# A change to a kernel

A Trainium2 kernel in Tile for eight cores. Each change is traced through the code before it is run; then its result is given, and at the end why.

## The inputs

From the reference program:

~~~python
kernel_name = 'mk_seq_postln_d1_jaxref_r4_0efc3c'
_drawn_inputs = setup_float32
def setup_float32(seed: int=0):
    np.random.seed(seed)
    _w = jnp.asarray
    def _L0_attn_setup():
        import jax, jax.numpy as jnp
        import numpy as np
        key = jax.random.key(0)
        ks = jax.random.split(key, 6)
        B, T, D, N = (8, 1024, 256, 16)
        s = 0.02
        return {'x': jax.random.normal(ks[0], (B, T, D), jnp.float32), 'Wd': jax.random.normal(ks[1], (D, D), jnp.float32) * s, 'bd': jnp.zeros((D,), jnp.float32), 'Wb': jax.random.normal(ks[2], (D, N), jnp.float32) * s, 'bb': jnp.zeros((N,), jnp.float32), 'Wc': jax.random.normal(ks[3], (D, N), jnp.float32) * s, 'bc': jnp.zeros((N,), jnp.float32), 'Wo': jax.random.normal(ks[4], (D, D), jnp.float32) * s, 'bo': jnp.zeros((D,), jnp.float32), 'A': jax.random.normal(ks[5], (D, N), jnp.float32) * 0.01}
    _L0_attn_in = _L0_attn_setup()
    def _L0_ffn_setup():
        import jax, jax.numpy as jnp
        import numpy as np
        B, S, H, I, E = (2, 1024, 256, 128, 8)
        key = jax.random.key(0)
        ks = jax.random.split(key, 5)
        scale_h = 1.0 / np.sqrt(H)
        scale_i = 1.0 / np.sqrt(I)
        return {'hidden_states': jax.random.normal(ks[0], (B, S, H), dtype=jnp.float32), 'gate_w': jax.random.normal(ks[1], (E, H), dtype=jnp.float32) * scale_h, 'w_gate': jax.random.normal(ks[2], (E, I, H), dtype=jnp.float32) * scale_h, 'w_up': jax.random.normal(ks[3], (E, I, H), dtype=jnp.float32) * scale_h, 'w_down': jax.random.normal(ks[4], (E, H, I), dtype=jnp.float32) * scale_i}
    _L0_ffn_in = _L0_ffn_setup()
    _d = {'L0_attn_x': _L0_attn_in['x'], 'L0_attn_Wd': _L0_attn_in['Wd'], 'L0_attn_bd': _L0_attn_in['bd'], 'L0_attn_Wb': _L0_attn_in['Wb'], 'L0_attn_bb': _L0_attn_in['bb'], 'L0_attn_Wc': _L0_attn_in['Wc'], 'L0_attn_bc': _L0_attn_in['bc'], 'L0_attn_Wo': _L0_attn_in['Wo'], 'L0_attn_bo': _L0_attn_in['bo'], 'L0_attn_A': _L0_attn_in['A'], 'L0_ffn_gate_w': _L0_ffn_in['gate_w'], 'L0_ffn_w_gate': _L0_ffn_in['w_gate'], 'L0_ffn_w_up': _L0_ffn_in['w_up'], 'L0_ffn_w_down': _L0_ffn_in['w_down']}
    _x0 = _d['L0_attn_x']
    _d['L0_attn_x'] = jax.random.normal(jax.random.fold_in(jax.random.key(0), 1), (4, 1024, 256), dtype=_x0.dtype)
    del _x0
    return _d
def setup_float32(seed=0):
    import zlib
    import numpy as np
    out = dict(_drawn_inputs(seed))
    spreads = {'L0_attn_bd': (0.0, 0.1),
     'L0_attn_bb': (0.0, 0.1),
     'L0_attn_bc': (0.0, 0.1),
     'L0_attn_bo': (0.0, 0.1)}
    factors = {}
    for name, (base, spread) in spreads.items():
        noise = np.random.default_rng([zlib.crc32(name.encode()), seed]).standard_normal(out[name].shape)
        drawn = base * np.exp(spread * noise) if base else spread * noise
        out[name] = jnp.asarray(drawn.astype(out[name].dtype))
    for name, factor in factors.items():
        out[name] = (out[name] * factor).astype(out[name].dtype)
    return out
def setup_inputs():
    return {k: jnp.asarray(v).astype(jnp.bfloat16) for k, v in setup_float32(0).items()}
~~~

## The kernel

This version passes the check below.

~~~python
import math
from concourse import bass, mybir
from concourse.masks import make_identity
from concourse.libnrt import logical_to_physical_core_id, get_dma_mask_from_physical, PhysicalAddress
BF = mybir.dt.bfloat16
F32 = mybir.dt.float32
U32 = mybir.dt.uint32
ACT = mybir.ActivationFunctionType
OP = mybir.AluOpType
AX = mybir.AxisListType
ET = mybir.EngineType
T = 512
D = 256
N = 16
E = 8
I = 128
EPS = 1e-5
BIG = 1e30
L = 80
def input_shard_spec():
    return {"L0_attn_x": (("core_a", "core_b"), None, None)}
def kernel(tc, ins, outs):
    nc = tc.nc
    out = outs[0]
    x = ins["L0_attn_x"]
    Wd, bd = ins["L0_attn_Wd"], ins["L0_attn_bd"]
    Wb, bb = ins["L0_attn_Wb"], ins["L0_attn_bb"]
    Wc, bc = ins["L0_attn_Wc"], ins["L0_attn_bc"]
    Wo, bo, A = ins["L0_attn_Wo"], ins["L0_attn_bo"], ins["L0_attn_A"]
    gw = ins["L0_ffn_gate_w"]
    w_gate, w_up, w_down = ins["L0_ffn_w_gate"], ins["L0_ffn_w_up"], ins["L0_ffn_w_down"]
    def mm(o, l, r, start=True, stop=True):
        nc.tensor.matmul(o, l, r, start=start, stop=stop)
    V, S, G = nc.vector, nc.scalar, nc.gpsimd
    row = lambda h: h[:].rearrange("(a d) -> a d", a=1)
    col = lambda h: h[:].rearrange("(k p) -> p k", p=128)
    kp = lambda h: h[:, :].rearrange("(k p) d -> p k d", p=128)
    with tc.sbuf_pool(name="sb", bufs=1) as sb, tc.psum_pool(name="ps", bufs=1) as ps:
        def st(shape, dt, name):
            return sb.tile(shape, dt, name=name)
        bank = [ps.tile([128, 512], F32, name=f"bank{i}") for i in range(8)]
        xT = st([128, 2, 2 * T], BF, "xT")
        WoT = st([128, 2, D], BF, "WoT")
        x_tok = st([128, 4, D], BF, "x_tok")
        wgT = st([128, 2, E * I], BF, "wgT")
        wuT = st([128, 2, E * I], BF, "wuT")
        wdT = st([128, E * D], BF, "wdT")
        Wd_sb = st([128, 2, D], BF, "Wd_sb")
        Wo_sb = st([128, 2, D], BF, "Wo_sb")
        AW = st([128, 2, 3, 128], BF, "AW")
        gw_sb = st([E, D], BF, "gw_sb")
        bdb = st([128, 2], BF, "bdb")
        bbb = st([L, 1], BF, "bbb")
        boT = st([128, 2], BF, "boT")
        boB = st([128, D], BF, "boB")
        bcB = st([128, N], BF, "bcB")
        Wsm = st([128, 2, 32], BF, "Wsm")
        with tc.manual_schedule(engines={ET.PE, ET.DVE, ET.Activation, ET.Pool, ET.SP}):
            warm = st([128, 256], F32, "warm")
            V.memset(warm[:], 0.0)
            V.memset(bbb[:], 0.0)
            V.memset(AW[:].rearrange("p a b c -> p (a b c)").bitcast(F32), 0.0)
            H = T // 2
            nc.sync.dma_start_transpose(out=xT[:, :, 0:T], in_=x[0][0:T])
            nc.scalar.dma_start(out=Wd_sb[:], in_=kp(Wd))
            nc.sync.dma_start_transpose(out=xT[:, :, T:2 * T], in_=x[0][T:2 * T])
            nc.scalar.dma_start(out=bdb[:], in_=col(bd))
            nc.scalar.dma_start(out=Wo_sb[:], in_=kp(Wo))
            nc.sync.dma_start(out=bbb[0:N, :], in_=bb[:].rearrange("(p a) -> p a", a=1))
            nc.sync.dma_start(out=bbb[32:48, :], in_=bb[:].rearrange("(p a) -> p a", a=1))
            nc.scalar.dma_start(out=boT[:], in_=col(bo))
            pid = nc.sync.partition_id()
            nc.sync.dma_start(out=x_tok[:], in_=x[0][bass.ds((pid % 2) * T, T)].rearrange("(c p) d -> p c d", p=128))
            nc.sync.dma_start_transpose(out=wgT[:], in_=w_gate[:, :, :].rearrange("e i h -> (e i) h"))
            nc.sync.dma_start_transpose(out=wuT[:], in_=w_up[:, :, :].rearrange("e i h -> (e i) h"))
            nc.sync.dma_start_transpose(out=wdT[:].rearrange("p (o r) -> p o r", o=1), in_=w_down[:, :, :].rearrange("e h i -> (e h) i"))
            nc.gpsimd.dma_start(out=gw_sb[:], in_=gw[:, :])
            nc.gpsimd.dma_start(out=AW[:, :, 1, 0:N], in_=kp(Wb))
            nc.gpsimd.dma_start(out=AW[:, :, 0, 0:N], in_=kp(A))
            identF = st([128, 128], F32, "identF")
            make_identity(nc, identF[:])
            nc.gpsimd.dma_start(out=boB[:], in_=row(bo).to_broadcast([128, D]))
            nc.gpsimd.dma_start(out=Wsm[:, :, 0:N], in_=kp(Wc))
            nc.gpsimd.dma_start(out=bcB[:], in_=row(bc).to_broadcast([128, N]))
            rcv = [st([128, 8, n, D], BF, f"recv{i}") for i, n in enumerate((2, 1, 1, 1))]
            def ms(w):
                G.memset(rcv[w][:, 1:8].rearrange("p a b c -> p (a b c)").bitcast(F32), 0.0)
            ms(0)
            tiny = st([128, 1], F32, "tiny")
            V.memset(tiny[:], 0.0)
            tiny2 = st([128, 2], F32, "tiny2")
            S.activation(tiny2[:, 0:1], tiny[:], ACT.Softplus)
            negD = st([128, 2, 128], BF, "negD")
            V.memset(negD[:].rearrange("p a b -> p (a b)").bitcast(F32), 0.0)
            onep = st([128, 128], BF, "onep")
            V.memset(onep[:], 1.0 / 128)
            one = st([128, H], BF, "one")
            V.memset(one[:], 1.0)
            V.memset(negD[:, 0, 0:N], -1.0 / D)
            V.memset(negD[:, 1, 32:48], -1.0 / D)
            V.memset(negD[:, 1, 64:L], -1.0 / D)
            mhalf = st([128, 4], F32, "mhalf")
            V.memset(mhalf[:], -0.5)
            epsT = st([128, 1], F32, "epsT")
            V.memset(epsT[:], EPS)
            mone = st([48, 1], F32, "mone")
            V.memset(mone[:], -1.0)
            econ = st([48, 1], F32, "econ")
            V.memset(econ[:], math.e)
            warmb = warm[:].bitcast(BF)
            def dummy(n, b):
                for _ in range(n):
                    mm(bank[b][:, :], warmb[:, 0:128], warmb[:, :])
            dummy(6, 7)
            aq = [bank[0][:, 0:H], bank[3][:, 0:H]]
            for q in range(2):
                mm(aq[q], onep[:, :], one[:, :], True, False)
            flagsrc = st([48, 4], F32, "flagsrc")
            V.memset(flagsrc[:], 0.0)
            V.memset(flagsrc[0:N, 0:1], 1.0)
            V.memset(flagsrc[0:N, 3:4], 1.0)
            V.memset(flagsrc[32:48, 1:2], 1.0)
            iota8 = st([128, E], F32, "iota8")
            for e in range(E):
                V.memset(iota8[:, e:e + 1], float(e))
            init = st([L, 1], F32, "init")
            V.memset(init[:], 0.0)
            V.memset(init[64:L, :], 1.0)
            I48 = st([48, N], F32, "I48")
            V.memset(I48[:], 0.0)
            Ifs = st([128, N], F32, "Ifs")
            V.memset(Ifs[:], 0.0)
            vp = nc.vector.partition_id()
            fl = st([48, 2], F32, "fl")
            V.tensor_copy(fl[:, 0:1], flagsrc[:, bass.ds(vp % 2, 1)])
            V.tensor_copy(fl[:, 1:2], flagsrc[:, bass.ds(vp % 2 + 2, 1)])
            vown = (vp % 2) * T
            X = st([128, T], F32, "X")
            V.memset(X[:], 0.0)
            sm = bank[1]
            pb = sm[:, 192:256]
            bdT = st([128, 2], F32, "bdT")
            bbT = st([L, 1], F32, "bbT")
            gsum = st([E, 1], F32, "gsum")
            gmean = st([E, 1], F32, "gmean")
            gwc = st([E, D], F32, "gwc")
            ident = st([128, 128], BF, "ident")
            V.tensor_copy(ident[:], identF[:])
            identB = st([128, 128], BF, "identB")
            V.tensor_scalar(identB[:], identF[:], -BIG, None, op0=OP.mult)
            V.tensor_copy(I48[0:N, :], identF[0:N, 0:N])
            V.tensor_copy(I48[32:48, :], identF[32:48, 32:48])
            V.tensor_copy(bdT[:], bdb[:])
            V.tensor_reduce(gsum[:], gw_sb[:], AX.X, OP.add)
            V.tensor_copy(AW[:, :, 2, 32:48], AW[:, :, 1, 0:N])
            V.tensor_scalar(gmean[:], gsum[:], 1.0 / D, None, op0=OP.mult)
            V.tensor_copy(AW[:, :, 0, 32:48], AW[:, :, 0, 0:N])
            V.tensor_scalar(gwc[:], gw_sb[:], gmean[:], None, op0=OP.subtract)
            sp = [st([128, 2, T], BF, "sp0"), st([128, 2, T], BF, "sp1")]
            nB = st([L, T], F32, "nB")
            b1 = st([L, T], F32, "b1")
            def delta(dst, k, toks):
                for j in range(2):
                    mm(dst, Wd_sb[:, j, k * 128:(k + 1) * 128], xT[:, j, toks], j == 0, j == 1)
            def soft(src, h, k, sl):
                S.activation(sp[h][:, k, sl], src, ACT.Softplus, bias=bdT[:, k:k + 1], scale=1.0)
            qs = [slice(0, H), slice(H, T)]
            for k in range(2):
                delta(bank[4 + k][:, :], k, slice(0, T))
                soft(bank[4 + k][:, :], 0, k, slice(0, T))
            ownT = st([128, 2, T], BF, "ownT")
            Wlo = st([128, 2, 16], BF, "Wlo")
            pS = st([128, 24], F32, "pS")
            bog = pS[:, 16:24]
            ghi = Wsm[:, :, 16:24]
            pg = pb[:, 0:16].rearrange("p (k e) -> p k e", k=2)
            pw = pS[:, 0:16].rearrange("p (k e) -> p k e", k=2)
            sA = st([48, 1], F32, "sA")
            fsA = st([48, 2], F32, "fsA")
            nmA = st([48, 1], F32, "nmA")
            eA = st([48, 1], F32, "eA")
            eA1 = st([48, 1], F32, "eA1")
            IP = st([N, N], F32, "IP")
            V.tensor_scalar(bbT[:], bbb[:], -1.0, None, op0=OP.mult)
            V.tensor_copy(ownT[:], xT[:, :, bass.ds(vown, T)])
            for k in range(2):
                delta(bank[6 + k][:, :], k, slice(T, 2 * T))
            for q in qs:
                for k in range(2):
                    soft(bank[6 + k][:, q], 1, k, q)
            xb = st([128, 4, D], F32, "xb")
            def ch_xb(c):
                G.tensor_tensor(xb[:, c, :], x_tok[:, c, :], boB[:], op=OP.add)
            bq = [bank[2][:, 0:H], bank[4][:, 0:H]]
            def bmm(i):
                for h in range(2):
                    for j in range(2):
                        mm(bq[i], AW[:, j, 1 + h, :], xT[:, j, slice(h * T + i * H, h * T + i * H + H)], h == 0 and j == 0, h == 1 and j == 1)
            def amm(i):
                for h in range(2):
                    for k in range(2):
                        mm(aq[i], negD[:, h, :], sp[h][:, k, qs[i]], False, h == 1 and k == 1)
            def b_(i):
                V.scalar_tensor_tensor(b1[:, qs[i]], aq[i][0:L, :], -1.0, nB[:, qs[i]], op0=OP.add, op1=OP.mult)
            def scan(i):
                V.tensor_tensor_scan(X[0:L, qs[i]], aq[i][0:L, :], b1[:, qs[i]], init[:] if i == 0 else X[0:L, H - 1:H], OP.mult, OP.add)
            bmm(0)
            V.tensor_scalar(nB[:, qs[0]], bq[0][0:L, :], -1.0, bbT[:], op0=OP.mult, op1=OP.add)
            for k in range(2):
                mm(pb[:, 40:41], AW[:, k, 0, :], negD[:, 0, 0:1], k == 0, k == 1)
            for k in range(2):
                nc.tensor.transpose(pb[:, k * 8:8 + k * 8], gwc[:, k * 128:(k + 1) * 128], identF[0:E, 0:E])
            V.tensor_copy(nmA[:], pb[0:48, 40:41])
            V.tensor_copy(ghi, pg)
            V.tensor_tensor(Wlo[:, :, 0:8], pg, ghi, op=OP.subtract)
            G.tensor_tensor(eA[:], econ[:], nmA[:], op=OP.pow)
            G.tensor_scalar(eA1[:], eA[:], 1.0, None, op0=OP.add)
            G.tensor_tensor(sA[:], eA1[:], mone[:], op=OP.pow)
            G.tensor_scalar(fsA[:], fl[:], sA[:], None, op0=OP.mult)
            ch_xb(0)
            amm(0)
            bmm(1)
            S.activation(nB[:, qs[1]], bq[1][0:L, :], ACT.Identity, bias=bbT[:], scale=-1.0)
            b_(0)
            scan(0)
            amm(1)
            b_(1)
            scan(1)
            for o in range(2):
                for k in range(2):
                    mm(bank[6][:, o * 256 + k * 128:o * 256 + k * 128 + 128], Wo_sb[:, k, o * 128:(o + 1) * 128], ident[:])
            S.activation(WoT[:], bank[6][:, :].rearrange("p (o d) -> p o d", o=2), ACT.Identity)
            S.activation(Ifs[0:48, :], I48[:], ACT.Identity, scale=fsA[:, 0:1])
            S.activation(IP[:], I48[0:N, :], ACT.Identity, scale=fsA[0:N, 1:2])
            zv = lambda c: bank[4 + c // 2][:, (c % 2) * 256:(c % 2 + 1) * 256]
            def zmm(c):
                for j in range(2):
                    mm(zv(c), ownT[:, j, c * 128:(c + 1) * 128], Wo_sb[:, j, :], j == 0, j == 1)
            Cb = st([128, 4, N], F32, "Cb")
            lx = st([128, 4, E], F32, "lx")
            smc = bank[3][:, 256:320].rearrange("p (c f) -> p c f", c=4)
            smg = sm[:, 64:128].rearrange("p (c f) -> p c f", c=4)
            def bcast(ap, n):
                return ap.unsqueeze(1).to_broadcast([128, 4, n])
            for c in range(4):
                zmm(c)
            ch_xb(1)
            for d in range(2):
                n = 0
                for o in range(2):
                    for r in (Wsm[:, o, 16:24], Wlo[:, o, 0:8]):
                        mm(pb[:, 16 + d * 8:24 + d * 8], WoT[:, o, d * 128:(d + 1) * 128], r, n == 0, n == 3)
                        n += 1
            n = 0
            for k in range(2):
                for r in (Wsm[:, k, 16:24], Wlo[:, k, 0:8]):
                    mm(pb[:, 32:40], boT[:, k:k + 1].to_broadcast([128, 128]), r, n == 0, n == 3)
                    n += 1
            hps = [bank[2][:, 0:N]] + [bank[7][:, c * N:(c + 1) * N] for c in range(3)]
            s = st([128, 4], F32, "s")
            v = st([128, 4, D], BF, "v")
            mv = st([128, 4, 2], F32, "mv")
            rh = st([128, 4], F32, "rh")
            xsT = st([128, 4, 2, 128], BF, "xsT")
            mine = st([128, 4, D], BF, "mine")
            lg = st([128, 4, E], F32, "lg")
            mx = st([128, 4, 8], F32, "mx")
            ix = st([128, 4, 8], U32, "ix")
            ixf = st([128, 4], F32, "ixf")
            nb = st([128, 4, E], BF, "nb")
            th = st([128, 4], F32, "th")
            r = st([128, 4], F32, "r")
            nmr = st([128, 4], F32, "nmr")
            xs = st([128, 4, D], BF, "xs")
            bn = st([128, 4, 6], F32, "bn")
            vr = st([128, 4], F32, "vr")
            jk = st([128, N], F32, "jk")
            zs = st([128, 4, D], F32, "zs")
            def ch_hps(c):
                mm(hps[c], X[:, c * 128:(c + 1) * 128], Ifs[:, :])
            def ch_s(c):
                V.tensor_tensor_reduce(jk[:], hps[c], Cb[:, c, :], 1.0, 0.0, OP.mult, OP.add, s[:, c:c + 1])
            def ch_v_dve(c):
                V.scalar_tensor_tensor(v[:, c, :], zv(c), s[:, c:c + 1], xb[:, c, :], op0=OP.mult, op1=OP.add)
            def ch_zs(c):
                S.activation(zs[:, c, :], zv(c), ACT.Identity, scale=s[:, c:c + 1])
            def ch_vadd(c):
                G.tensor_tensor(v[:, c, :], zs[:, c, :], xb[:, c, :], op=OP.add)
            def ch_stat(c):
                V.bn_stats(bn[:, c, :], v[:, c, :])
                V.bn_aggr(mv[:, c, :], bn[:, c, :])
                V.tensor_scalar(vr[:, c:c + 1], mv[:, c, 1:2], 4.0, 4.0 * EPS, op0=OP.mult, op1=OP.add)
            def ch_ix(c, n=1):
                for q in range(c, c + n):
                    V.max_index(ix[:, q, :], mx[:, q, :], lg[:, q, :])
                V.tensor_copy(ixf[:, c:c + n], ix[:, c:c + n, 0])
                V.tensor_tensor(nb[:, c:c + n, :], iota8[:].unsqueeze(1).to_broadcast([128, n, E]), ixf[:, c:c + n].unsqueeze(2).to_broadcast([128, n, E]), op=OP.not_equal)
            def ch_pow(c0, n):
                G.tensor_tensor(rh[:, c0:c0 + n], vr[:, c0:c0 + n], mhalf[:, 0:n], op=OP.pow)
            def ch_tanh(c):
                S.activation(th[:, c:c + 1], mx[:, c, 0:1], ACT.Tanh, scale=rh[:, c:c + 1])
            def ch_r(c, n=1):
                V.scalar_tensor_tensor(r[:, c:c + n], th[:, c:c + n], 1.0, rh[:, c:c + n], op0=OP.add, op1=OP.mult)
            def ch_nmr(c, n):
                V.scalar_tensor_tensor(nmr[:, c:c + n], mv[:, c:c + n, 0], -1.0, r[:, c:c + n], op0=OP.mult, op1=OP.mult)
            def ch_xs(c):
                V.tensor_scalar(xs[:, c, :], v[:, c, :], mv[:, c, 0:1], r[:, c:c + 1], op0=OP.subtract, op1=OP.mult)
            def ch_xs_act(c):
                S.activation(xs[:, c, :], v[:, c, :], ACT.Identity, bias=nmr[:, c:c + 1], scale=r[:, c:c + 1])
            def ch_T(c):
                for k in range(2):
                    mm(sm[:, 256 + k * 128:384 + k * 128], xs[:, c, k * 128:(k + 1) * 128], ident[:])
            def ch_Tc(c):
                S.activation(xsT[:, c, :, :], sm[:, 256:512].rearrange("p (k t) -> p k t", k=2), ACT.Identity)
            gu_banks = [(bank[5], bank[6]), (bank[4], bank[7])]
            acc_bank = [bank[0], bank[3], bank[0], bank[3]]
            hs = {}
            def gu_g(k):
                c, g = k // 2, k % 2
                ub, gb = gu_banks[(k + 1) % 2]
                for e in range(4):
                    ee = 4 * g + e
                    oo = gb[:, e * 128:(e + 1) * 128]
                    for j in range(2):
                        mm(oo, wgT[:, j, ee * 128:(ee + 1) * 128], xsT[:, c, j, :], j == 0, False)
                    mm(oo, nb[:, c, ee:ee + 1].to_broadcast([128, 128]), identB[:], False, True)
                sg = st([128, 512], BF, f"sg{k}")
                S.activation(sg[:], gb[:, :], ACT.Silu)
                hs[k] = (st([128, 512], BF, f"h{k}"), sg, ub)
            def gu_u(k):
                c, g = k // 2, k % 2
                ub, gb = gu_banks[(k + 1) % 2]
                for e in range(4):
                    ee = 4 * g + e
                    for j in range(2):
                        mm(ub[:, e * 128:(e + 1) * 128], wuT[:, j, ee * 128:(ee + 1) * 128], xsT[:, c, j, :], j == 0, j == 1)
            def hmul(k):
                h, sg, ub = hs[k]
                V.tensor_tensor(h[:], ub[:, :], sg[:], op=OP.mult)
            def down(k):
                c, g = k // 2, k % 2
                for e in range(4):
                    ee = 4 * g + e
                    if ee == 0:
                        mm(acc_bank[c][:, 0:256], dg[:, c, :], v[:, c, :], True, False)
                    mm(acc_bank[c][:, 0:256], hs[k][0][:, e * 128:(e + 1) * 128], wdT[:, ee * 256:(ee + 1) * 256], False, ee == 7)
            dg = st([128, 4, 128], BF, "dg")
            bnf = st([128, 4, 6], F32, "bnf")
            m2 = st([128, 4, 2], F32, "m2")
            vrf = st([128, 4], F32, "vrf")
            r2 = st([128, 4], F32, "r2")
            def diag(c):
                G.tensor_scalar(dg[:, c, :], ident[:], rh[:, c:c + 1], 2.0, op0=OP.mult, op1=OP.mult)
            def ln_s(c):
                V.bn_stats(bnf[:, c, :], acc_bank[c][:, 0:256])
                V.bn_aggr(m2[:, c, :], bnf[:, c, :])
            def ln_a(c):
                ln_s(c)
                V.tensor_scalar(vrf[:, c:c + 1], m2[:, c, 1:2], EPS, None, op0=OP.add)
                G.tensor_tensor(r2[:, c:c + 1], vrf[:, c:c + 1], mhalf[:, 0:1], op=OP.pow)
            def ln_b(c):
                V.tensor_scalar(mine[:, c, :], acc_bank[c][:, 0:256], m2[:, c, 0:1], r2[:, c:c + 1], op0=OP.subtract, op1=OP.mult)
            def ln_last(c):
                ln_s(c)
                S.activation(vrf[:, c:c + 1], m2[:, c, 1:2], ACT.Sqrt, bias=epsT[:])
                V.reciprocal(r2[:, c:c + 1], vrf[:, c:c + 1])
                ln_b(c)
            S.activation(pS[:], pb[:, 16:40], ACT.Identity)
            S.activation(tiny2[:, 1:2], tiny[:], ACT.Silu)
            G.tensor_copy(Wsm[:, :, 24:32], pw)
            G.tensor_tensor(Wlo[:, :, 8:16], pw, Wsm[:, :, 24:32], op=OP.subtract)
            ch_xb(2); ch_xb(3)
            dummy(1, 6)
            V.tensor_scalar(Ifs[64:L, :], IP[:], X[0:N, T - 1:T], None, op0=OP.mult)
            for c in range(4):
                for j in range(2):
                    mm(smc[:, c, :], ownT[:, j, c * 128:(c + 1) * 128], Wsm[:, j, 0:N], j == 0, j == 1)
            V.tensor_tensor(Cb[:], smc, bcast(bcB[:], N), op=OP.add)
            ch_hps(0)
            ch_s(0); ch_v_dve(0); ch_stat(0); ch_pow(0, 1)
            ch_hps(1)
            for c in range(4):
                for j in range(2):
                    l = ownT[:, j, c * 128:(c + 1) * 128]
                    mm(smg[:, c, :], l, Wsm[:, j, 16:32], j == 0, False)
                    mm(smg[:, c, :], l, Wlo[:, j, :], False, j == 1)
            ch_hps(2); ch_hps(3)
            dummy(5, 6)
            ch_s(1); ch_zs(1); ch_vadd(1)
            V.tensor_tensor(lx[:], smg[:, :, 0:8], bcast(bog, E), op=OP.add)
            V.scalar_tensor_tensor(lg[:, 0, :], smg[:, 0, 8:16], s[:, 0:1], lx[:, 0, :], op0=OP.mult, op1=OP.add)
            V.max(mx[:, 0, :], lg[:, 0, :])
            ch_tanh(0)
            ch_ix(0)
            ch_s(2); ch_zs(2); ch_vadd(2)
            ch_r(0); ch_xs(0)
            ch_T(0); ch_Tc(0)
            ch_s(3); ch_zs(3)
            ch_stat(1); ch_pow(1, 1); diag(0); ch_vadd(3)
            V.tensor_tensor(lg[:, 1:4, :], smg[:, 1:4, 8:16], s[:, 1:4].unsqueeze(2).to_broadcast([128, 3, E]), op=OP.mult)
            V.tensor_tensor(lg[:, 1:4, :], lg[:, 1:4, :], lx[:, 1:4, :], op=OP.add)
            for c in range(1, 4):
                V.max(mx[:, c, :], lg[:, c, :])
            ch_tanh(1); diag(1)
            gu_g(0)
            gu_u(0)
            V.bn_stats(bn[:, 2, :], v[:, 2, :])
            ch_r(1); ch_xs(1)
            V.bn_aggr(mv[:, 2, :], bn[:, 2, :])
            V.tensor_scalar(vr[:, 2:3], mv[:, 2, 1:2], 4.0, 4.0 * EPS, op0=OP.mult, op1=OP.add)
            hmul(0)
            ch_ix(1, 3)
            gu_g(1); ch_T(1); ch_Tc(1); gu_u(1); down(0)
            ch_stat(3); ch_pow(2, 2)
            gu_g(2); hmul(1); ch_tanh(2); ch_tanh(3); gu_u(2); down(1)
            ch_r(2, 2); ch_nmr(2, 2); ch_xs_act(2); ch_xs_act(3)
            diag(2); diag(3)
            ms(1); ms(2); ms(3)
            gu_g(3); ch_T(2); ch_Tc(2); hmul(2); gu_u(3); ln_a(0); down(2)
        of = out[:, :, :].rearrange("a b c -> (a b) c").rearrange("(r c p) d -> p r c d", r=8, p=128)
        with tc.collective(replica_groups=[list(range(8))], shared_outs=[t[:] for t in rcv], sems=4) as cc:
            def send(w, c0, c1, p0=0, p1=128):
                sem = cc.sems[w]
                rv = rcv[w]
                for arm in tc.SwitchCoreId([ET.Pool], n=512):
                    rk = arm.logical % 8
                    base = arm.logical - rk
                    tp = logical_to_physical_core_id(base, arm.node_id_4)
                    tpa = PhysicalAddress.from_phys(tp, node_id=arm.node_id_4)
                    if rk != 0:
                        m = get_dma_mask_from_physical(arm.pa.phys, tp)
                        cc.remote_dma(rv[p0:p1, rk, :, :], mine[p0:p1, c0:c1, :], remote_sem=sem, pid=tpa.pnc, routing_id=tpa.rid, dma_engine_mask=m)
                    else:
                        cc.wait_entry_barrier(synchronizes=[rv[p0:p1, :, :, :]])
                        tot = sum(get_dma_mask_from_physical(logical_to_physical_core_id(base + k, arm.node_id_4), tp).bit_count() for k in range(1, 8))
                        cc.wait_inc(sem, tot, acquire=[rv[p0:p1, 1:8, :, :]])
                for c in range(c0, c1):
                    nc.sync.dma_start(out=of[p0:p1, 1:8, c, :], in_=rv[p0:p1, 1:8, c - c0, :])
            def own(c0, c1):
                nc.scalar.dma_start(out=of[:, 0, c0:c1, :], in_=mine[:, c0:c1, :])
            with tc.manual_schedule(engines={ET.PE, ET.DVE, ET.Activation, ET.Pool, ET.SP}):
                gu_g(4); hmul(3); gu_u(4); ln_b(0); down(3)
                gu_g(5); ch_T(3); ch_Tc(3); hmul(4); gu_u(5); ln_a(1); down(4)
                gu_g(6); hmul(5); gu_u(6); ln_b(1); send(0, 0, 2); down(5)
                gu_g(7); hmul(6); gu_u(7); ln_a(2); down(6); hmul(7); ln_b(2); send(1, 2, 3)
                down(7)
                S.activation(tiny2[:, 0:1], epsT[:], ACT.Sqrt)
                ln_last(3)
                send(2, 3, 4, 0, 64); send(3, 3, 4, 64, 128)
                own(0, 4)
~~~

## The check

Each version is built for the chip and then run in the instruction-level simulator with its race detector on. The run must end, and the outputs must be finite and agree with the reference within bounds. A version can fail by a data race, a semaphore race, a deadlock, NaN or inf, wrong values, a read of memory that it has not written, or a refusal by the build. The simulator fills memory that was never written with NaN and refuses most reads of bytes that still belong to an earlier tile. Tile gives a tile its slot at its first write; tiles of one tag take their slots in the order in which the code first writes them, while other ready work may be reordered; a deadlock over slots is found when the kernel is built.

## Change 1, to the kernel above

~~~diff
--- before.py
+++ after.py
@@ -82,10 +82,10 @@
             nc.gpsimd.dma_start(out=boB[:], in_=row(bo).to_broadcast([128, D]))
             nc.gpsimd.dma_start(out=Wsm[:, :, 0:N], in_=kp(Wc))
             nc.gpsimd.dma_start(out=bcB[:], in_=row(bc).to_broadcast([128, N]))
-            rcv = [st([128, 8, n, D], BF, f"recv{i}") for i, n in enumerate((2, 1, 1, 1))]
+            rcv = [st([128, 8, n, D], BF, f"recv{i}") for i, n in enumerate((1, 1, 1, 1))]
             def ms(w):
                 G.memset(rcv[w][:, 1:8].rearrange("p a b c -> p (a b c)").bitcast(F32), 0.0)
-            ms(0)
+            ms(0); ms(1)
             tiny = st([128, 1], F32, "tiny")
             V.memset(tiny[:], 0.0)
             tiny2 = st([128, 2], F32, "tiny2")
@@ -145,15 +145,18 @@
             gmean = st([E, 1], F32, "gmean")
             gwc = st([E, D], F32, "gwc")
             ident = st([128, 128], BF, "ident")
+            identB = st([128, 128], BF, "identB")
+            IPP = st([128, N], F32, "IPP")
+            IPX = st([128, 2, N], F32, "IPX")
+            V.tensor_copy(bdT[:], bdb[:])
+            V.memset(IPP[:], 0.0)
+            V.memset(IPX[:], 0.0)
             V.tensor_copy(ident[:], identF[:])
-            identB = st([128, 128], BF, "identB")
-            V.tensor_scalar(identB[:], identF[:], -BIG, None, op0=OP.mult)
-            V.tensor_copy(I48[0:N, :], identF[0:N, 0:N])
-            V.tensor_copy(I48[32:48, :], identF[32:48, 32:48])
-            V.tensor_copy(bdT[:], bdb[:])
             V.tensor_reduce(gsum[:], gw_sb[:], AX.X, OP.add)
             V.tensor_copy(AW[:, :, 2, 32:48], AW[:, :, 1, 0:N])
             V.tensor_scalar(gmean[:], gsum[:], 1.0 / D, None, op0=OP.mult)
+            V.tensor_copy(I48[0:N, :], identF[0:N, 0:N])
+            V.tensor_copy(I48[32:48, :], identF[32:48, 32:48])
             V.tensor_copy(AW[:, :, 0, 32:48], AW[:, :, 0, 0:N])
             V.tensor_scalar(gwc[:], gw_sb[:], gmean[:], None, op0=OP.subtract)
             sp = [st([128, 2, T], BF, "sp0"), st([128, 2, T], BF, "sp1")]
@@ -165,29 +168,33 @@
             def soft(src, h, k, sl):
                 S.activation(sp[h][:, k, sl], src, ACT.Softplus, bias=bdT[:, k:k + 1], scale=1.0)
             qs = [slice(0, H), slice(H, T)]
-            for k in range(2):
-                delta(bank[4 + k][:, :], k, slice(0, T))
-                soft(bank[4 + k][:, :], 0, k, slice(0, T))
             ownT = st([128, 2, T], BF, "ownT")
             Wlo = st([128, 2, 16], BF, "Wlo")
             pS = st([128, 24], F32, "pS")
+            pgS = st([128, 16], F32, "pgS")
             bog = pS[:, 16:24]
             ghi = Wsm[:, :, 16:24]
-            pg = pb[:, 0:16].rearrange("p (k e) -> p k e", k=2)
+            pg = pgS[:].rearrange("p (k e) -> p k e", k=2)
             pw = pS[:, 0:16].rearrange("p (k e) -> p k e", k=2)
             sA = st([48, 1], F32, "sA")
             fsA = st([48, 2], F32, "fsA")
             nmA = st([48, 1], F32, "nmA")
             eA = st([48, 1], F32, "eA")
             eA1 = st([48, 1], F32, "eA1")
-            IP = st([N, N], F32, "IP")
             V.tensor_scalar(bbT[:], bbb[:], -1.0, None, op0=OP.mult)
+            V.tensor_copy(IPP[64:L, :], identF[64:L, 64:L])
+            pcs = [(0, 0, 0), (0, 1, 0), (0, 0, 1), (1, 0, 0), (1, 1, 0), (0, 1, 1), (1, 0, 1), (1, 1, 1)]
+            def piece(i):
+                h, k, q = pcs[i]
+                d = bank[4 + i % 4][:, 0:H]
+                delta(d, k, slice(h * T + q * H, h * T + q * H + H))
+                soft(d, h, k, qs[q])
+            for i in range(5):
+                piece(i)
+            for k in range(2):
+                mm(pb[:, 40:41], AW[:, k, 0, :], negD[:, 0, 0:1], k == 0, k == 1)
+            V.tensor_copy(nmA[:], pb[0:48, 40:41])
             V.tensor_copy(ownT[:], xT[:, :, bass.ds(vown, T)])
-            for k in range(2):
-                delta(bank[6 + k][:, :], k, slice(T, 2 * T))
-            for q in qs:
-                for k in range(2):
-                    soft(bank[6 + k][:, q], 1, k, q)
             xb = st([128, 4, D], F32, "xb")
             def ch_xb(c):
                 G.tensor_tensor(xb[:, c, :], x_tok[:, c, :], boB[:], op=OP.add)
@@ -206,57 +213,50 @@
                 V.tensor_tensor_scan(X[0:L, qs[i]], aq[i][0:L, :], b1[:, qs[i]], init[:] if i == 0 else X[0:L, H - 1:H], OP.mult, OP.add)
             bmm(0)
             V.tensor_scalar(nB[:, qs[0]], bq[0][0:L, :], -1.0, bbT[:], op0=OP.mult, op1=OP.add)
-            for k in range(2):
-                mm(pb[:, 40:41], AW[:, k, 0, :], negD[:, 0, 0:1], k == 0, k == 1)
-            for k in range(2):
-                nc.tensor.transpose(pb[:, k * 8:8 + k * 8], gwc[:, k * 128:(k + 1) * 128], identF[0:E, 0:E])
-            V.tensor_copy(nmA[:], pb[0:48, 40:41])
-            V.tensor_copy(ghi, pg)
-            V.tensor_tensor(Wlo[:, :, 0:8], pg, ghi, op=OP.subtract)
             G.tensor_tensor(eA[:], econ[:], nmA[:], op=OP.pow)
             G.tensor_scalar(eA1[:], eA[:], 1.0, None, op0=OP.add)
             G.tensor_tensor(sA[:], eA1[:], mone[:], op=OP.pow)
             G.tensor_scalar(fsA[:], fl[:], sA[:], None, op0=OP.mult)
             ch_xb(0)
+            piece(5)
+            piece(6)
             amm(0)
+            b_(0)
+            scan(0)
+            piece(7)
             bmm(1)
             S.activation(nB[:, qs[1]], bq[1][0:L, :], ACT.Identity, bias=bbT[:], scale=-1.0)
-            b_(0)
-            scan(0)
             amm(1)
             b_(1)
             scan(1)
+            for k in range(2):
+                nc.tensor.transpose(pb[:, k * 8:8 + k * 8], gwc[:, k * 128:(k + 1) * 128], identF[0:E, 0:E])
+            S.activation(pgS[:], pb[:, 0:16], ACT.Identity)
+            G.tensor_copy(ghi, pg)
+            G.tensor_tensor(Wlo[:, :, 0:8], pg, ghi, op=OP.subtract)
             for o in range(2):
                 for k in range(2):
                     mm(bank[6][:, o * 256 + k * 128:o * 256 + k * 128 + 128], Wo_sb[:, k, o * 128:(o + 1) * 128], ident[:])
+            S.activation(Ifs[0:48, :], I48[:], ACT.Identity, scale=fsA[:, 0:1])
+            S.activation(IPX[0:N, :, :], I48[0:N, :].unsqueeze(1).to_broadcast([N, 2, N]), ACT.Identity, scale=fsA[0:N, 1:2])
             S.activation(WoT[:], bank[6][:, :].rearrange("p (o d) -> p o d", o=2), ACT.Identity)
-            S.activation(Ifs[0:48, :], I48[:], ACT.Identity, scale=fsA[:, 0:1])
-            S.activation(IP[:], I48[0:N, :], ACT.Identity, scale=fsA[0:N, 1:2])
             zv = lambda c: bank[4 + c // 2][:, (c % 2) * 256:(c % 2 + 1) * 256]
             def zmm(c):
                 for j in range(2):
                     mm(zv(c), ownT[:, j, c * 128:(c + 1) * 128], Wo_sb[:, j, :], j == 0, j == 1)
-            Cb = st([128, 4, N], F32, "Cb")
+            CG = st([128, 4, 2 * N], F32, "CG")
             lx = st([128, 4, E], F32, "lx")
-            smc = bank[3][:, 256:320].rearrange("p (c f) -> p c f", c=4)
+            smc = bank[2][:, 256:320].rearrange("p (c f) -> p c f", c=4)
             smg = sm[:, 64:128].rearrange("p (c f) -> p c f", c=4)
             def bcast(ap, n):
                 return ap.unsqueeze(1).to_broadcast([128, 4, n])
             for c in range(4):
-                zmm(c)
+                for j in range(2):
+                    mm(smc[:, c, :], ownT[:, j, c * 128:(c + 1) * 128], Wsm[:, j, 0:N], j == 0, j == 1)
+            zmm(0); zmm(1)
             ch_xb(1)
-            for d in range(2):
-                n = 0
-                for o in range(2):
-                    for r in (Wsm[:, o, 16:24], Wlo[:, o, 0:8]):
-                        mm(pb[:, 16 + d * 8:24 + d * 8], WoT[:, o, d * 128:(d + 1) * 128], r, n == 0, n == 3)
-                        n += 1
-            n = 0
-            for k in range(2):
-                for r in (Wsm[:, k, 16:24], Wlo[:, k, 0:8]):
-                    mm(pb[:, 32:40], boT[:, k:k + 1].to_broadcast([128, 128]), r, n == 0, n == 3)
-                    n += 1
-            hps = [bank[2][:, 0:N]] + [bank[7][:, c * N:(c + 1) * N] for c in range(3)]
+            SX = [bank[7][:, 0:64].rearrange("p (c f) -> p c f", c=2), bank[2][:, 0:64].rearrange("p (c f) -> p c f", c=2)]
+            PP = [bank[6][:, 0:32].rearrange("p (c f) -> p c f", c=2), bank[6][:, 32:64].rearrange("p (c f) -> p c f", c=2)]
             s = st([128, 4], F32, "s")
             v = st([128, 4, D], BF, "v")
             mv = st([128, 4, 2], F32, "mv")
@@ -274,12 +274,18 @@
             xs = st([128, 4, D], BF, "xs")
             bn = st([128, 4, 6], F32, "bn")
             vr = st([128, 4], F32, "vr")
-            jk = st([128, N], F32, "jk")
+            jk = st([128, 2 * N], F32, "jk")
             zs = st([128, 4, D], F32, "zs")
             def ch_hps(c):
-                mm(hps[c], X[:, c * 128:(c + 1) * 128], Ifs[:, :])
+                l = X[:, c * 128:(c + 1) * 128]
+                mm(SX[c // 2][:, c % 2, 0:N], l, Ifs[:, :])
+                mm(PP[c // 2][:, c % 2, :], l, IPP[:, :])
+            def ch_carry(p):
+                mm(SX[p][:, :, N:2 * N], X[:, T - 1:T].to_broadcast([128, 128]), IPX[:, :, :])
+            def ch_G(p):
+                V.tensor_tensor(CG[:, 2 * p:2 * p + 2, N:2 * N], PP[p], CG[:, 2 * p:2 * p + 2, 0:N], op=OP.mult)
             def ch_s(c):
-                V.tensor_tensor_reduce(jk[:], hps[c], Cb[:, c, :], 1.0, 0.0, OP.mult, OP.add, s[:, c:c + 1])
+                V.tensor_tensor_reduce(jk[:], SX[c // 2][:, c % 2, :], CG[:, c, :], 1.0, 0.0, OP.mult, OP.add, s[:, c:c + 1])
             def ch_v_dve(c):
                 V.scalar_tensor_tensor(v[:, c, :], zv(c), s[:, c:c + 1], xb[:, c, :], op0=OP.mult, op1=OP.add)
             def ch_zs(c):
@@ -365,34 +371,43 @@
                 S.activation(vrf[:, c:c + 1], m2[:, c, 1:2], ACT.Sqrt, bias=epsT[:])
                 V.reciprocal(r2[:, c:c + 1], vrf[:, c:c + 1])
                 ln_b(c)
+            V.tensor_tensor(CG[:, :, 0:N], smc, bcast(bcB[:], N), op=OP.add)
+            ch_hps(0); ch_hps(1)
+            ch_G(0)
+            ch_carry(0)
+            ch_s(0); ch_v_dve(0); ch_stat(0); ch_pow(0, 1)
+            for d in range(2):
+                n = 0
+                for o in range(2):
+                    for rr in (Wsm[:, o, 16:24], Wlo[:, o, 0:8]):
+                        mm(pb[:, 16 + d * 8:24 + d * 8], WoT[:, o, d * 128:(d + 1) * 128], rr, n == 0, n == 3)
+                        n += 1
+            n = 0
+            for k in range(2):
+                for rr in (Wsm[:, k, 16:24], Wlo[:, k, 0:8]):
+                    mm(pb[:, 32:40], boT[:, k:k + 1].to_broadcast([128, 128]), rr, n == 0, n == 3)
+                    n += 1
             S.activation(pS[:], pb[:, 16:40], ACT.Identity)
             S.activation(tiny2[:, 1:2], tiny[:], ACT.Silu)
             G.tensor_copy(Wsm[:, :, 24:32], pw)
             G.tensor_tensor(Wlo[:, :, 8:16], pw, Wsm[:, :, 24:32], op=OP.subtract)
-            ch_xb(2); ch_xb(3)
-            dummy(1, 6)
-            V.tensor_scalar(Ifs[64:L, :], IP[:], X[0:N, T - 1:T], None, op0=OP.mult)
-            for c in range(4):
-                for j in range(2):
-                    mm(smc[:, c, :], ownT[:, j, c * 128:(c + 1) * 128], Wsm[:, j, 0:N], j == 0, j == 1)
-            V.tensor_tensor(Cb[:], smc, bcast(bcB[:], N), op=OP.add)
-            ch_hps(0)
-            ch_s(0); ch_v_dve(0); ch_stat(0); ch_pow(0, 1)
-            ch_hps(1)
+            ch_xb(2)
+            zmm(2); zmm(3)
             for c in range(4):
                 for j in range(2):
                     l = ownT[:, j, c * 128:(c + 1) * 128]
                     mm(smg[:, c, :], l, Wsm[:, j, 16:32], j == 0, False)
                     mm(smg[:, c, :], l, Wlo[:, j, :], False, j == 1)
-            ch_hps(2); ch_hps(3)
-            dummy(5, 6)
+            ch_hps(2); ch_hps(3); ch_carry(1)
+            dummy(6, 3)
+            V.tensor_scalar(identB[:], identF[:], -BIG, None, op0=OP.mult)
             ch_s(1); ch_zs(1); ch_vadd(1)
             V.tensor_tensor(lx[:], smg[:, :, 0:8], bcast(bog, E), op=OP.add)
             V.scalar_tensor_tensor(lg[:, 0, :], smg[:, 0, 8:16], s[:, 0:1], lx[:, 0, :], op0=OP.mult, op1=OP.add)
             V.max(mx[:, 0, :], lg[:, 0, :])
             ch_tanh(0)
             ch_ix(0)
-            ch_s(2); ch_zs(2); ch_vadd(2)
+            ch_G(1); ch_s(2); ch_zs(2); ch_xb(3); ch_vadd(2)
             ch_r(0); ch_xs(0)
             ch_T(0); ch_Tc(0)
             ch_s(3); ch_zs(3)
@@ -410,12 +425,12 @@
             V.tensor_scalar(vr[:, 2:3], mv[:, 2, 1:2], 4.0, 4.0 * EPS, op0=OP.mult, op1=OP.add)
             hmul(0)
             ch_ix(1, 3)
-            gu_g(1); ch_T(1); ch_Tc(1); gu_u(1); down(0)
+            gu_g(1); gu_u(1); ch_T(1); ch_Tc(1); down(0)
             ch_stat(3); ch_pow(2, 2)
             gu_g(2); hmul(1); ch_tanh(2); ch_tanh(3); gu_u(2); down(1)
             ch_r(2, 2); ch_nmr(2, 2); ch_xs_act(2); ch_xs_act(3)
             diag(2); diag(3)
-            ms(1); ms(2); ms(3)
+            ms(2); ms(3)
             gu_g(3); ch_T(2); ch_Tc(2); hmul(2); gu_u(3); ln_a(0); down(2)
         of = out[:, :, :].rearrange("a b c -> (a b) c").rearrange("(r c p) d -> p r c d", r=8, p=128)
         with tc.collective(replica_groups=[list(range(8))], shared_outs=[t[:] for t in rcv], sems=4) as cc:
@@ -439,12 +454,12 @@
             def own(c0, c1):
                 nc.scalar.dma_start(out=of[:, 0, c0:c1, :], in_=mine[:, c0:c1, :])
             with tc.manual_schedule(engines={ET.PE, ET.DVE, ET.Activation, ET.Pool, ET.SP}):
-                gu_g(4); hmul(3); gu_u(4); ln_b(0); down(3)
+                gu_g(4); hmul(3); gu_u(4); ln_b(0); send(0, 0, 1); down(3)
                 gu_g(5); ch_T(3); ch_Tc(3); hmul(4); gu_u(5); ln_a(1); down(4)
-                gu_g(6); hmul(5); gu_u(6); ln_b(1); send(0, 0, 2); down(5)
-                gu_g(7); hmul(6); gu_u(7); ln_a(2); down(6); hmul(7); ln_b(2); send(1, 2, 3)
+                gu_g(6); hmul(5); gu_u(6); ln_b(1); send(1, 1, 2); down(5)
+                gu_g(7); hmul(6); gu_u(7); ln_a(2); down(6); hmul(7); ln_b(2); send(2, 2, 3)
                 down(7)
                 S.activation(tiny2[:, 0:1], epsT[:], ACT.Sqrt)
                 ln_last(3)
-                send(2, 3, 4, 0, 64); send(3, 3, 4, 64, 128)
+                send(3, 3, 4)
                 own(0, 4)
~~~

### Trace

1. Hunks in order.
- `rcv` widths go from (2,1,1,1) to (1,1,1,1); `ms(1)` joins `ms(0)`.
- The DVE preamble is reordered: `identB` leaves, and `IPP` [128,16] and `IPX` [128,2,16] (F32) arrive, zeroed.
- Deltas become eight `piece(i)` of 256 columns in banks 4–7; `pgS` is new; `IP` goes; the `pb[:, 40:41]` matmul and the `nmA` copy move up.
- The gate transposes move after `scan(1)`; ACT fills `pgS`, and Pool makes `ghi` and `Wlo`.
- `smc` moves from bank 3 to bank 2; `CG` [128,4,32] replaces `Cb`; `SX` uses banks 7 and 2, `PP` bank 6.
- `ch_hps` changes; `ch_carry` and `ch_G` are new; `ch_s` runs over 32 columns.
- The middle section is reordered; the dummies go to bank 3; `identB` is written late.
- `ch_T(1)` follows `gu_u(1)`; `ms(1)` leaves the late group.
- The sends become (0,0,1), (1,1,2), (2,2,3), (3,3,4).

2. Piece coverage. `pcs` by i: (0,0,0) bank 4, (0,1,0) bank 5, (0,0,1) bank 6, (1,0,0) bank 7, (1,1,0) bank 4, (0,1,1) bank 5, (1,0,1) bank 6, (1,1,1) bank 7. All eight (h,k,q) occur once. `amm(0)` reads q=0, which is pieces 0, 1, 3, 4, all in `range(5)`. `amm(1)` reads q=1, pieces 2, 5, 6, 7, and piece 7 precedes it. The last token slice is 512+256 to 1024, inside `xT`. Nothing is read unwritten.

3. Bank reuse by pieces. Is piece 4 written over piece 0 before Softplus has read it? Both are slices of tile `bank4`, and the tracker records the ACT read before the PE write, so a wait is emitted. `bmm(1)` then takes `bank[4][:, 0:H]` after piece 4 is read, by the same rule. `bdT` is copied before the first `soft`. Closed.

4. Does any start flag break the open groups? `aq` opens with `mm(aq[q], onep, one, True, False)` in banks 0 and 3, and the Trainium skill's PSUM page says a later `first_mm` clears the whole bank's bits on the written quadrants. Between that and `amm(1)`, PE writes banks 4–7, 2 (`bmm(0)`), 1 (`pb`) and, in `amm(0)` without a start, bank 0. No start falls in banks 0 and 3. `smc` formerly started in bank 3; it now starts in bank 2, where `bq[0]` is finished and read by the `nB` scalar op. `dummy(6, 3)` comes after `scan(1)` has read `aq[1]`, which the tracker orders. `down(1)` later opens bank 3 with True. The groups survive.

5. The moved `nmA` chain. `mm(pb[:, 40:41], AW[:, k, 0, :], negD[:, 0, 0:1], ...)` needs `AW[:, :, 0, 32:48]`, copied on DVE earlier in the text, and `AW[:, :, 0, 0:N]` from DMA. Pool then makes `eA`, `eA1`, `sA`, `fsA`. The later transposes start in bank 1, but column 40 has been copied out. The PE, DVE, Pool, ACT edges all run forward in text order, so no circular wait arises.

6. `pgS` legality. Can Pool take `pg`? It is now a view of SBUF `pgS`, written by `S.activation(pgS[:], pb[:, 0:16], ...)`; leaving it in PSUM would have been illegal. `ghi` is [128,2,8] and so is `pg`. The `Wlo` subtraction reads partitions the same Pool core wrote. `Wlo[:, :, 0:8]` and `ghi` precede the `pb[:, 16:...]` matmuls. Closed.

7. Is the split state formula the same? Before, row 64+n of `Ifs` held fs1[n]·X[n,T-1], giving h[t,n] = local + X[64+n,t]·fs1[n]·X[n,T-1], then a dot product with C. Now `Ifs[64:L]` stays zero from `V.memset(Ifs[:], 0.0)`, so `SX[..., 0:N]` is the local part. `IPP[64:L]` is the diagonal block of `identF`, so `PP` is X[64+n,t]. `IPX[0:N]` is fs1 times identity, zero elsewhere, so the carry is X[n,T-1]·fs1[n], broadcast to every output row by the repeated stationary column. `CG[N:2N] = PP*C`. The 32-column sum equals the old sum. Rows 48–63 of X meet zeros and are finite: a is 1 there and b1 is 0. Rows 80–127 are memset.

8. Shapes in the new matmuls. `ch_carry`: stationary [128,128] F32 with step 0, moving [128,2,16] F32, output [128,2,16] with outer step 32 inside one bank, 32 columns in all. Partitions come from dim 0 alone. Repeated stationary columns already appear with `boT`, there in bf16; here the operand is F32, and no multi-dimensional moving operand was used before. The access patterns need only element steps, which the engine's operands express; 16-column contiguous runs also keep the output regular. No rule stated by the Trainium skill forbids it; a small residue remains over the builder's own shape checks.

9. First reads of `SX`, `PP`, `CG`. For c=0: `CG[:, :, 0:N]` from `smc`, `ch_hps(0); ch_hps(1)`, `ch_G(0)` covers chunks 0 and 1, `ch_carry(0)` fills columns 16:32 of both chunks, then `ch_s(0)`. `ch_s(1)` needs nothing more. For c=2, 3: `ch_hps(2); ch_hps(3); ch_carry(1)` before, and `ch_G(1)` immediately before `ch_s(2)`. Each start clears only bits, not data, and every region is one single-matmul group, so neighbours keep their values. One PSUM input per DVE instruction holds in `ch_G` and `ch_s`.

10. Bank lifetimes afterwards. Bank 6: `WoT` is read by ACT, then `PP`, then `gu_g(1)` uses it as `gb` after `ch_G(1)`. Bank 7: `SX[0]` is finished at `ch_s(1)`, before `gu_g(0)`. Bank 5: `zmm(2); zmm(3)` after piece 5, read by `ch_zs(2)` and `ch_zs(3)` before `gu_u(1)`. Bank 4: chunks 0 and 1 are read before `gu_u(0)`. Bank 2: `smc` is read by DVE before `SX[1]` is written. Cross-engine same-bank pairs, such as DVE on `PP[0]` and PE on `PP[1]`, are slices of one tile and are serialized.

11. Other moved reads. `identB` is written before `gu_g(0)`. `ch_xb(3)` precedes `ch_vadd(2)`, hence also `ch_vadd(3)`; `ch_xb(2)` is earlier. `r` is a tile by the time the moved loops run; they use `rr`, so `r` is not overwritten. `Cb`, `hps` and `IP` have no remaining use. `ch_T(1)` after `gu_u(1)` still precedes `gu_g(2)`, which reads `xsT[:, 1]`.

12. Receives. Each `rcv[w]` has one chunk column; `rv[p0:p1, 1:8, c - c0, :]` has c-c0 = 0 in all four sends. `rv[p0:p1, rk, :, :]` is [128,1,256] against `mine[:, c0:c1, :]` [128,1,256]. Each semaphore 0–3 is used by one send, with one wait of `tot`. All four memsets precede the collective. `ln_b(0)` writes chunk 0 before `send(0, 0, 1)`, and likewise for the others; chunk 3 is sent whole once.

13. Can the earlier send deadlock? Rank 0's Pool waits in `send(0, 0, 1)` before the `ln_a(1)` pow. The other ranks reach their remote write with local work only, plus the entry barrier, which does not depend on rank 0's later pow. So rank 0 resumes.

14. Space. `rcv` falls from 20 KiB to 16 KiB per partition while the new tiles add well under 1 KiB. No space fault.

15. Forecast. No fault was found. The riskiest new access is the carry matmul into `SX[p][:, :, N:2 * N]`, read by `ch_s`; `ch_carry(0)` standing before `ch_s(0)`, with single-matmul groups, closes it. The residue is a builder objection to its operand form. The version should pass.

Verdict before the run: it passes the check (chance of passing: 87 in 100).

### Result

The version passed the check.

## Why change 1 passed

A near version was refused by the build:

~~~text
AssertionError: Scalar1 (dt.float32) and Scalar2 (dt.bfloat16) are both pointer scalars; the engine reads both at one dtype (imm_dtype) — match their dtypes or pass one as a literal.
~~~

From that version to this one:

~~~diff
--- before.py
+++ after.py
@@ -380,11 +380,11 @@
                 n = 0
                 for o in range(2):
-                    for r in (Wsm[:, o, 16:24], Wlo[:, o, 0:8]):
-                        mm(pb[:, 16 + d * 8:24 + d * 8], WoT[:, o, d * 128:(d + 1) * 128], r, n == 0, n == 3)
+                    for rr in (Wsm[:, o, 16:24], Wlo[:, o, 0:8]):
+                        mm(pb[:, 16 + d * 8:24 + d * 8], WoT[:, o, d * 128:(d + 1) * 128], rr, n == 0, n == 3)
                         n += 1
             n = 0
             for k in range(2):
-                for r in (Wsm[:, k, 16:24], Wlo[:, k, 0:8]):
-                    mm(pb[:, 32:40], boT[:, k:k + 1].to_broadcast([128, 128]), r, n == 0, n == 3)
+                for rr in (Wsm[:, k, 16:24], Wlo[:, k, 0:8]):
+                    mm(pb[:, 32:40], boT[:, k:k + 1].to_broadcast([128, 128]), rr, n == 0, n == 3)
                     n += 1
             S.activation(pS[:], pb[:, 16:40], ACT.Identity)
~~~

The easiest place to break was a Python name. `r = st([128, 4], F32, "r")` is a tile that `ch_r`, `ch_nmr`, `ch_xs` and `ch_xs_act` look up when they are called. In the kernel before the change, the two loops `for r in (Wsm[...], Wlo[...])` stood above that line, so the tile assignment came last and protected it. The change moves the loops below it. Renamed to `for rr in (...)`, they leave `r` as the F32 tile.

The near version kept `for r in`. After its last trip `r` was `Wlo[:, 1, 0:8]`, a BF slice. In `ch_xs(0)`, `V.tensor_scalar(xs[:, c, :], v[:, c, :], mv[:, c, 0:1], r[:, c:c + 1], ...)` then had an F32 first pointer scalar and a BF second one. The message names exactly that pair of dtypes, though not the instruction; `ch_xs(0)` is the likely one, being the first call with two pointer scalars of which one is `r`. The deciding rule, one dtype for both pointer scalars, is in the message and in the Trainium skill's VectorE page.

The preceding `ch_r(0)` has the literal 1.0 as its scalar, so this rule does not stop it there. Only the loop name differs between the two versions.

On a chip. No chip run of this version is shown, and a pass in the simulator leaves that open.

The trace in hindsight. The forecast was right. Step 11 decided it: the moved loops "use `rr`, so `r` is not overwritten", though it did not say which dtype rule a lost `r` would break. Step 13 is false in "Rank 0's Pool waits in `send(0, 0, 1)`" as far as the arrivals are meant: `cc.wait_inc` by default executes nothing and holds no engine; it declares the coming count, and this core's later accesses to the `acquire=` buffer, here the `nc.sync.dma_start` reads of `rv`, wait for it. Its conclusion of no deadlock stands. Step 8's doubt over the builder's view of the F32 carry operand is settled: it was accepted. Step 4 is false in "`down(1)` later opens bank 3 with True": `down(k)` has `c = k // 2`, so `down(1)` goes on in bank 0 without a start, and `down(2)` opens bank 3; its conclusion that the groups survive stands. Step 7's algebra and step 14's 20 and 16 KiB recount correctly.

To carry over. When loops are moved below a tile assignment in the same function, check whether a loop variable rebinds a name that helper closures read later, and compare the dtypes of both pointer scalars in each VectorE instruction that uses it.
